# A change to a kernel

A Trainium2 kernel in raw Bass. Each change is traced through the code before it is run; then its result is given, and at the end why.

## The inputs

From the reference program:

~~~python
kernel_name = 'mk_gnn_resnorm_d4_gnn_r32_5c7e2c'
~~~

The reference program's inputs, by name, type and shape:

~~~text
x: float32 [3125, 96]
src: int32 [103125]
dst: int32 [103125]
edge_attr_96: float32 [103125, 96]
edge_weight: float32 [103125]
L0_gnn_weight: float32 [96, 96]
L0_gnn_bias: float32 [96]
L1_gnn_W1: float32 [96, 96]
L1_gnn_b1: float32 [96]
L1_gnn_W2: float32 [96, 96]
L1_gnn_b2: float32 [96]
L1_gnn_W3: float32 [96, 96]
L1_gnn_b3: float32 [96]
L2_gnn_W1: float32 [96, 96]
L2_gnn_b1: float32 [96]
L2_gnn_W2: float32 [96, 96]
L2_gnn_b2: float32 [96]
L2_gnn_gn1_w: float32 [96]
L2_gnn_gn1_b: float32 [96]
L2_gnn_gn1_a: float32 [96]
L2_gnn_gn2_w: float32 [96]
L2_gnn_gn2_b: float32 [96]
L2_gnn_gn2_a: float32 [96]
L3_gnn_Wq: float32 [96, 96]
L3_gnn_bq: float32 [96]
L3_gnn_Wk: float32 [96, 96]
L3_gnn_bk: float32 [96]
L3_gnn_We: float32 [96, 96]
L3_gnn_be: float32 [96]
L3_gnn_Wv: float32 [96, 96]
L3_gnn_bv: float32 [96]
~~~

## The kernel

This version passes the check below. Parts that the changes do not touch are left out, as marked.

~~~python
from contextlib import ExitStack
import numpy as np
import concourse.bass as bass
from concourse import mybir
F32 = mybir.dt.float32
BF16 = mybir.dt.bfloat16
I32 = mybir.dt.int32
ALU = mybir.AluOpType
ACT = mybir.ActivationFunctionType
AX = mybir.AxisListType
P = 128
HALF_P = P // 2
N = 3125
D = 96
# ... lines 15 to 17 left out
NT = -(-N // P)
NPAD = NT * P
LAST = N - (NT - 1) * P
COLS = 3136
BANK = 512
NB = -(-N // BANK)
BLOCKS = [(b * BANK, min(N, (b + 1) * BANK)) for b in range(NB)]
HALF = (NB // 2) * BANK
PB = 5
G = 8
NG = -(-E // (P * G))
ET = NG * G
EPAD = ET * P
DUMP = NPAD * COLS
# ... lines 32 to 36 left out
LANES = N // NT
# ... lines 38 to 43 left out
QPARTS = 3
Q_LANES = QPARTS * SPAN_Q
NQ = ET // Q4
SLOTS = 8
ROUNDS = NQ // SLOTS
ROWW = D + HEADS
# ... lines 50 to 56 left out
class Phase:
    def __init__(self, nc, stack, name):
        self.nc, self.stack, self.name, self.sems = nc, stack, name, []
# ... lines 60 to 63 left out
    def sb(self, name, shape, dt=F32):
        return self.stack.enter_context(self.nc.sbuf_tensor(f"{self.name}_{name}", shape, dt))
    def ps(self, name, shape):
        return self.stack.enter_context(self.nc.psum_tensor(f"{self.name}_{name}", shape, F32))
    def sem(self, name):
        self.sems.append(self.nc.alloc_semaphore(f"{self.name}_{name}"))
        return self.sems[-1]
# ... lines 71 to 90 left out
def build_adjacency(nc, key, dst_i, w_cols, src_flat, dst_flat, key_dram, dstf_dram, adj):
    ctx = ExitStack()
    with ctx:
        mem = Phase(nc, ctx, "build_adjacency")
        zero = mem.sb("zero", [P, COLS])
        w = mem.sb("w", [P, ET])
        rest = mem.sb("rest", [P, ET])
# ... lines 98 to 106 left out
        before = mem.sb("before", [P, P], BF16)
# ... lines 108 to 116 left out
        loaded = mem.sem("loaded")
# ... lines 118 to 121 left out
        consts_ready = mem.sem("consts_ready")
# ... lines 123 to 131 left out
        def _(sp):
# ... lines 133 to 138 left out
            def load(g, s):
                keys = key_dram[bass.ds(g * (G * P), G * P)].partition_broadcast(P)
                sp.dma_start(keyrow[:, s, :], keys).then_inc(row_landed[s], 16)
# ... lines 142 to 150 left out
        def _(act):
            act.wait_ge(zero_ready, 1)
            zeros = zero[:, :].unsqueeze(1).broadcast_to((P, 2, COLS))
            rows = adj[0:DUMP, :].rearrange("(t p c) two -> t p (c two)", p=P, c=COLS)
# ... lines 155 to 297 left out
def first_pass(nc, x_nm, adj, adj_count, adj_weight, x, agg):
    ctx = ExitStack()
    with ctx:
        mem = Phase(nc, ctx, "first_pass")
# ... lines 302 to 308 left out
        acc = mem.ps("acc", [P, NB * BANK])
        loaded = mem.sem("loaded")
# ... lines 311 to 319 left out
        rows = adj[0:DUMP, :].rearrange("(t p c) two -> t p c two", p=P, c=COLS)
# ... lines 321 to 323 left out
        def _(sp):
            sp.dma_start(x[:], x_nm).then_inc(loaded, 16)
            def load(t, s):
                sp.dma_start(pair[:, s], rows[bass.ds(t, 1)].squeeze(0)).then_inc(pair_landed[s], 16)
# ... lines 328 to 380 left out
        def _(dve):
# ... lines 382 to 405 left out
                for s in range(2):
                    scale(2 * i + s, s, i)
# ... lines 408 to 414 stand in the diff
        counts = mem.sb("counts", [P, NT, P], BF16)
        hot_lo = [mem.sb(f"hot_lo{s}", [P, 4, G, P], BF16) for s in range(2)]
# ... lines 417 to 438 left out
        rest_ready = mem.sem("rest_ready")
        piece_ready = mem.sem("piece_ready")
# ... lines 441 to 445 left out
        parts_ready = mem.sem("parts_ready")
        multiplied = mem.sem("multiplied")
# ... lines 448 to 453 stand in the diff
        tails_clear = mem.sem("tails_clear")
        overlap_clear = mem.sem("overlap_clear")
        folded = mem.sem("folded")
        odeg_ps = mem.sem("odeg_ps")
        odeg_ready = mem.sem("odeg_ready")
# ... lines 459 to 464 stand in the diff
            body(0, range(2, 4))
            for r in range(1, apart):
                body(r, range(4))
            if apart < LAST_ROUND:
                with eng.Fori(apart, LAST_ROUND) as r:
                    body(r, range(4))
# ... lines 471 to 476 stand in the diff
        def _(sp):
            sp.dma_start(x[0:LANES], x_lanes).then_inc(x_loaded, 16)
            for b in range(NT - 1):
                sp.wait_ge(block_done, b + 1)
# ... lines 481 to 495 stand in the diff
            nc.gpsimd.memset(nought[:], 0.0).then_inc(noughts_ready, 1)
            nc.gpsimd.memset(noughts[:], 0.0).then_inc(noughts_ready, 1)
            pool.wait_ge(hi_f_ready, 1)
            nc.gpsimd.memset(strip[:, :, :, slot(1)], 0.0).then_inc(strip_clear, 1)
            nc.gpsimd.memset(strip[:, :, :, slot(2).start:RING + REACH], 0.0).then_inc(strip_clear, 1)
            def clear(b, table, columns, done):
                nc.gpsimd.memset(strip[:, table, :, slot(b)][:, :, columns], 0.0).then_inc(done, 1)
            head, tail = slice(0, REACH), slice(REACH, LANES)
            for b in range(NT - 2):
                if b % SLOTS_B == 0:
                    pool.wait_ge(folded, b // SLOTS_B + 1)
                    nc.gpsimd.memset(strip[:, :, :, RING:RING + REACH], 0.0).then_inc(overlap_clear, 1)
                pool.wait_ge(converted, b + 1)
                clear(b, 0, head, heads_clear)
                pool.wait_ge(weights_stored[b % SLOTS_B], 16 * (b // SLOTS_B + 1))
# ... lines 511 to 516 stand in the diff
            nc.scalar.activation(lane_of[:], iota_i[:, 0:LANES + 1], ACT.Copy).then_inc(rows_ready, 1)
            act.wait_ge(rest_ready, 1)
            nc.scalar.activation(piece[:], parts[:, 2, :], ACT.Copy).then_inc(piece_ready, 1)
# ... lines 520 to 522 left out
            nc.scalar.activation(hi[:], hi_f[:], ACT.Copy).then_inc(hi_ready, 1)
            act.wait_ge(piece_ready, 1)
            nc.scalar.activation(parts[:, 1, :], piece[:], ACT.Copy).then_inc(middle_ready, 1)
            nc.scalar.activation(middle2[:], piece[:].unsqueeze(2).broadcast_to((P, ET, 2)), ACT.Copy).then_inc(middle_ready, 1)
            act.wait_ge(middle_ready, 1)
            def convert(r, n):
                if n == 0:
                    act.wait_ge(block_done, r - 1)
                    if reaches(r, 3):
                        act.wait_ge(counts_stored, 16 * (r - 2))
                some = slice(n * NT // 5, (n + 1) * NT // 5)
                done = nc.scalar.activation(counts[:, some, 0:LANES], strip[:, 0, some, bass.ds((r + 2) % SLOTS_B * LANES, LANES)], ACT.Copy)
                if n == 4:
                    done.then_inc(converted, 1)
            def body(r, batches):
                for k in batches:
                    g, s = 4 * r - 2 + k, k % 2
                    act.wait_ge(lo_ready, g + 1)
                    for j in range(G):
                        for part in range(2 if j < BY_ACT else 1):
                            done = nc.scalar.activation(hot_lo[s][:, 1 + part, j, :], hot_lo[s][:, 0, j, :], ACT.Copy,
                                                        scale=parts[:, part, bass.ds(g * G + j, 1)])
                        if j % 2 == 1:
                            done.then_inc(parts_ready, 1)
                            u = 4 * k + j // 2
                            if u in CONVERT_AT and reaches(r, 2):
                                convert(r, CONVERT_AT.index(u))
# ... lines 550 to 557 stand in the diff
            for k in range(54):
                nc.tensor.matmul(ps_four[k % 2][:, 0, 0:NT * REACH], nought[:], noughts[:], start=True, stop=True)
            def spots(g):
                why = "the first node of the place of a tile in the reach of its four, cut off at its end"
                _, at = nc.values_load_multi_w_load_instructions(in_reach[0:1, bass.ds(G * g, G)], engines=(mybir.EngineType.PE,), min_val=0,
# ... lines 563 to 592 left out
        def _(dve):
# ... lines 594 to 615 left out
            def places(g, s, half):
                n, m = PLACES // 2, G // 2
                table = place2[:, bass.ds(g * G + half * m, m), :].unsqueeze(2).broadcast_to((P, m, n, 2))
                row = place_of[:].rearrange("p (a two) -> p a two", two=2).unsqueeze(1).broadcast_to((P, m, n, 2))
# ... lines 620 to 631 left out
            def columns(g, n):
# ... lines 633 to 703 left out
            rounds(dve, body, LAST_ROUND)
            dve.wait_ge(odeg_ps, 1)
            nc.vector.tensor_scalar(ci[:], ps_odeg[:, 0:NT], 1.0, None, ALU.max).then_inc(odeg_ready, 1)
            dve.wait_ge(added, NQ)
            fold(LAST_ROUND + 1)
            dve.wait_ge(folded, (LAST_ROUND - 1) // SLOTS_B + 1)
# ... lines 710 to 716 stand in the diff
    W_SLOTS, C_SLOTS = 4, 4
    CHUNKS = NT // PB
    D3 = 3 * D
# ... lines 720 to 747 stand in the diff
        pos = mem.sb("pos", [P, NT])
        st = mem.sb("st", [P, 6])
# ... lines 750 to 754 left out
        mean5 = mem.sb("mean5", [P, PB])
        dif5 = mem.sb("dif5", [P, PB])
# ... lines 757 to 779 stand in the diff
        dis_max = mem.sem("dis_max")
        dis_sqrt = mem.sem("dis_sqrt")
# ... lines 782 to 800 left out
        hT_ready = mem.sem("hT_ready")
# ... lines 802 to 812 left out
        none_ready = mem.sem("none_ready")
        q_high = mem.sem("q_high")
        q_rest = mem.sem("q_rest")
        q_middle = mem.sem("q_middle")
# ... lines 817 to 825 stand in the diff
            return w_tab[c // 2][0:L].rearrange("p t c -> p (t c)")[:, at:at + PB * D3].rearrange("p (j d) -> p j d", d=D3)
        def count_job(j):
            return j // NT not in WEIGHTED
# ... lines 829 to 832 left out
        def chunk(c):
            return slice(PB * c, PB * (c + 1))
        def nodes(b):
# ... lines 836 to 842 stand in the diff
                    if n >= C_SLOTS:
                        before = n - C_SLOTS if n - C_SLOTS < NT else n - C_SLOTS + 3 * NT
                        sp.wait_ge(acc_done, before + 1)
                    sp.dma_start(c_tab[s][:].rearrange("p t c -> p (t c)"), c_blocks[j % NT]).then_inc(c_landed[s], 16)
                else:
                    n, s = w_index(j), w_index(j) % W_SLOTS
# ... lines 849 to 870 stand in the diff
            sp.dma_start(q3_dram[N:N + P, :], none_b[:]).then_inc(tables_stored, 16)
            for c in range(CHUNKS):
# ... lines 873 to 875 left out
                area = slice(PB * L * c, PB * L * (c + 1))
                sp.dma_start(kv_dram[area, :].rearrange("(t p) c -> p t c", p=L), kvq(c)[:, :, 0:2 * D]).then_inc(tables_stored, 16)
                if c < CHUNKS - 1:
# ... lines 879 to 888 stand in the diff
                pool.wait_ge(kvq_read[1], hi // 2)
                whole, left = kvq(c)[:, :, 2 * D:D3], rest[0][0:L]
                if c > 0:
                    pool.wait_ge(q3_ready, c)
                nc.gpsimd.tensor_copy(g3[0:L, chunk(c), 0:D], whole).then_inc(q_high, 1)
                pool.wait_ge(q_high, c + 1)
                nc.gpsimd.tensor_tensor(left, whole, g3[0:L, chunk(c), 0:D], ALU.subtract).then_inc(q_rest, 1)
                pool.wait_ge(q_rest, c + 1)
                nc.gpsimd.tensor_copy(g3[0:L, chunk(c), D:2 * D], left).then_inc(q_middle, 1)
                pool.wait_ge(q_middle, c + 1)
                nc.gpsimd.tensor_tensor(g3[0:L, chunk(c), 2 * D:D3], left, g3[0:L, chunk(c), D:2 * D], ALU.subtract).then_inc(q3_ready, 1)
        @block.scalar
        def _(act):
            def split(n, source):
                nc.scalar.copy(g3[0:L, chunk(n % CHUNKS), 0:D], source).then_inc(piece_ready, 1)
            def split_on(n):
                act.wait_ge(rest_ready, n + 1)
                nc.scalar.copy(g3[0:L, chunk(n % CHUNKS), D:2 * D], rest[n % 2][0:L]).then_inc(piece_ready, 1)
            for n in range(CHUNKS):
# ... lines 908 to 918 stand in the diff
            def first_g(b):
                act.wait_ge(x_ready, b + 1)
                if b == 0:
                    act.wait_ge(dis_ready, 1)
                nc.scalar.activation(g[0][0:L, b, :], x[0:L, b, :], ACT.Copy, scale=dis[0:L, b:b + 1]).then_inc(g_ready, 1)
            def out_copies(c):
                for t in range(PB * c, PB * (c + 1)):
                    if t % 2 == 0:
                        act.wait_ge(kvq_ps, t + 1)
                        nc.scalar.copy(kvq(c)[:, t - PB * c, :], ps_out[t % len(ps_out)][0:L, 0:D3]).then_inc(kvq_read[0], 1)
            def xT_copy(c):
                act.wait_ge(out_turned, c + 1)
                at = PB * c * L
                nc.scalar.copy(xT[0:D, at:at + 4 * L], acc[0][0:D, 0:4 * L])
                nc.scalar.copy(xT[0:D, at + 4 * L:at + PB * L], prod[0][0:D, 0:L]).then_inc(xT_ready, 1)
# ... lines 934 to 941 stand in the diff
                    else:
                        act.wait_ge(h_turned, c_index(j) + 1)
                        nc.scalar.copy(aggT[j % 2][0:D], turn[j % 2][0:D, 0:L]).then_inc(agg_ready, 1)
# ... lines 945 to 955 stand in the diff
                                first_g(late)
                    elif k == 3:
                        act.wait_ge(var_ready, NT + b + 1)
                        nc.scalar.activation(sd[:], mv[:, 1:2], ACT.Sqrt, bias=eps[:, 0:1]).then_inc(sd_ready, 1)
                        act.wait_ge(x_turned, b + 1)
                        nc.scalar.copy(feat[1][:, nodes(b)], turn[j % 2][0:D, 0:L]).then_inc(feat_ready, 1)
                    elif k > 3:
                        act.wait_ge(prod_done, j + 1)
                        nc.scalar.copy(feat[k % 2][:, nodes(b)], prod[j % 2][0:D, 0:L]).then_inc(prod_copied, 1)
                if k > 3:
# ... lines 966 to 969 left out
                    def relu(c):
                        area = slice(c * PB * L, (c + 1) * PB * L)
# ... lines 972 to 995 left out
        def _(pe):
            def turned(j):
                if count_job(j):
# ... lines 999 to 1001 left out
                    nc.tensor.transpose(turn[j % 2][0:D, 0:L], h[j % 2][0:L, :], ident[0:L, 0:L]).then_inc(h_turned, 1)
# ... lines 1003 to 1009 stand in the diff
                        pe.wait_ge(prod_copied, j - 2 - 4 * NT + 1)
# ... lines 1011 to 1016 stand in the diff
                    rows_in = D + (k == 0)
                    nc.tensor.matmul(out[0:L, 0:D], aggT[j % 2][0:rows_in], wsb[k][:], start=True, stop=True).then_inc(prod_done, 1)
            def x_turn(j):
                if j // NT == 3:
# ... lines 1021 to 1024 left out
                    nc.tensor.transpose(turn[j % 2][0:D, 0:L], x[0:L, b, :], ident[0:L, 0:L]).then_inc(x_turned, 1)
            def main(j, t):
                k, b = divmod(j, NT)
                if k in WEIGHTED:
# ... lines 1029 to 1033 left out
                    return nc.tensor.matmul(acc[j % 2][0:D, 0:L], g[(k - 1) % 2][0:L, t, :], w_tab[s][0:L, t, :], start=t == 0, stop=t == NT - 1)
                s = c_index(j) % C_SLOTS
                if t == 0:
                    pe.wait_ge(c_landed[s], 16 * (c_index(j) // C_SLOTS + 1))
                if b == 0:
                    if k == 0 and t % PB == 0:
                        pe.wait_ge(g3_ready, t // PB + 1)
                    if k == 4:
# ... lines 1042 to 1049 stand in the diff
                    if count_job(j - 2):
                        pe.wait_ge(sums_read, c_index(j - 2) + 1)
                    else:
                        pe.wait_ge(agg_ready, j - 2 + 1)
                for t in range(NT):
# ... lines 1055 to 1071 stand in the diff
                            turned(j - 1)
                        if t == at[1 if count_job(j - 1) else 0]:
# ... lines 1074 to 1118 left out
        def _(dve):
            def column(a, b):
                return a[0:L, b:b + 1]
            def spread(a, c):
                return a[0:L, chunk(c)].unsqueeze(2).broadcast_to((L, PB, D))
            def split(n, source):
                dve.wait_ge(piece_ready, 2 * n + 1)
                nc.vector.tensor_tensor(rest[n % 2][0:L], source, g3[0:L, chunk(n % CHUNKS), 0:D], ALU.subtract).then_inc(rest_ready, 1)
            def split_on(n):
                dve.wait_ge(piece_ready, 2 * n + 2)
# ... lines 1129 to 1167 stand in the diff
                if c_index(j) >= 2:
# ... lines 1169 to 1175 stand in the diff
                else:
                    nc.vector.reduce_sum(h[j % 2][0:L], pieces, axis=AX.X).then_inc(sums_read, 1)
                    dve.drain()
                    dve.sem_inc(h_ready, 1)
# ... lines 1180 to 1191 left out
            def finish(j):
# ... lines 1193 to 1209 left out
                nc.vector.tensor_copy(g3[0:L, b, 0:D], x[0:L, b, :])
                dve.drain()
                nc.vector.tensor_tensor(z[0:L], x[0:L, b, :], g3[0:L, b, 0:D], ALU.subtract)
                dve.drain()
# ... lines 1214 to 1219 stand in the diff
                nc.vector.memset(pos[:], 1.0)
                dve.drain()
                nc.vector.tensor_scalar(pos[0:L], dis[0:L], 0.0, None, ALU.is_gt)
                nc.vector.tensor_scalar(dis[0:L], dis[0:L], 1e-30, None, ALU.max)
                dve.drain()
                dve.sem_inc(dis_max, 1)
# ... lines 1226 to 1256 left out
            def residual(i, c):
                area = slice(c * PB * L, (c + 1) * PB * L)
# ... lines 1259 to 1287 left out
            def out_copies(c):
                for t in range(PB * c, PB * (c + 1)):
                    if t % 2 == 1:
                        dve.wait_ge(kvq_ps, t + 1)
                        nc.vector.tensor_copy(kvq(c)[:, t - PB * c, :], ps_out[t % len(ps_out)][0:L, 0:D3]).then_inc(kvq_read[1], 1)
# ... lines 1293 to 1296 left out
            sums(0)
            for j in range(1, NT):
# ... lines 1299 to 1305 stand in the diff
                finish(j)
                dve.drain()
# ... lines 1308 to 1343 left out
def first_layer_out(nc, ws, biases, ident, adj_weight, x, agg, w_deg, eps):
    ctx = ExitStack()
    with ctx:
        mem = Phase(nc, ctx, "first_layer_out")
# ... lines 1348 to 1354 left out
        no_in = mem.sb("no_in", [P, NT])
        cj = mem.sb("cj", [P, NT])
# ... lines 1357 to 1359 left out
        acc = mem.ps("acc", [P, NB * BANK])
        small = mem.ps("small", [P, NT, 2])
        loaded = mem.sem("loaded")
# ... lines 1363 to 1371 left out
        cj_max = mem.sem("cj_max")
        cj_sqrt = mem.sem("cj_sqrt")
# ... lines 1374 to 1378 left out
        def _(sp):
# ... lines 1380 to 1383 left out
            rest = adj_weight[N - LAST:N, N - LAST:N]
# ... lines 1385 to 1452 left out
def convolutions(nc, adj_count, adj_weight, weights, rows, columns, ident, x, w_deg, eps):
    W_PASSES, C_PASSES = 3, 2
# ... lines 1455 to 1457 left out
    with ctx:
        mem = Phase(nc, ctx, "convolutions")
# ... lines 1460 to 1465 left out
        wsb = [mem.sb(f"cw{k}", [D, D]) for k in range(W_PASSES + C_PASSES)]
# ... lines 1467 to 1470 left out
        pos = mem.sb("pos", [P, NT])
# ... lines 1472 to 1474 left out
        gst = mem.sb("gst", [D, NB, 6])
        gmv = mem.sb("gmv", [D, 2])
        gs = mem.sb("gs", [D, 8])
        acc = mem.ps("acc2", [P, NB * BANK])
        loaded = mem.sem("loaded")
# ... lines 1480 to 1494 left out
        hT_ready = mem.sem("hT_ready")
# ... lines 1496 to 1500 left out
        PASSES = W_PASSES + C_PASSES
        tables = [adj_weight] * W_PASSES + [adj_count] * C_PASSES
        @block.sync
        def _(sp):
# ... lines 1505 to 1510 left out
            def load(k, i, j):
                tile = tables[k].rearrange("(t p) c -> t p c", p=P)[bass.ds(SLOTS * i + j, 1)].squeeze(0)
                sp.dma_start(table[:, j, 0:N], tile[:, 0:N]).then_inc(table_landed[j], 16)
# ... lines 1514 to 1697 left out
        mem = Phase(nc, ctx, "examine_edges")
# ... lines 1699 to 1854 left out
def attention_tables(nc, kvq_w, kvq_b, kv_dram, q_dram, ident, x):
    ctx = ExitStack()
    with ctx:
        mem = Phase(nc, ctx, "attention_tables")
# ... lines 1859 to 1862 left out
        acc = mem.ps("acc3", [P, 4 * BANK])
        loaded = mem.sem("loaded")
# ... lines 1865 to 1869 left out
        tables_stored = mem.sem("tables_stored")
# ... lines 1871 to 1918 left out
def attention_windowed(nc, attr_T, we, src_i, rel, minus_node, first_node, dstf_dram, kv_dram, q3_dram, ident, x, eps, out):
    BANKS = 3
    ctx = ExitStack()
    with ctx:
        mem = Phase(nc, ctx, "attention_windowed")
# ... lines 1924 to 1950 left out
        loaded = mem.sem("loaded")
# ... lines 1952 to 1975 left out
        L = LANES
# ... lines 1977 to 1980 left out
        def _(sp):
# ... lines 1982 to 1984 left out
            def load(i, s):
                q = SLOTS * i + s
                if reaches(q, SLOTS):
                    sp.wait_ge(far_ready, q - SLOTS + 1)
                    sp.wait_ge(eq_ready, q - SLOTS + 1)
                sp.dma_start(attr[0:D, s, :], attr_T[:, bass.ds(q * (Q4 * P), Q4 * P)]).then_inc(edges_landed[s], 16)
                sp.dma_start(drow[:, s, :], dstf_dram[bass.ds(q * (Q4 * P), Q4 * P)].partition_broadcast(Q_LANES)).then_inc(edges_landed[s], 16)
                at = sp.value_load(first_node[0:1, bass.ds(q, 1)], min_val=0, max_val=N)
                sp.dma_start(q_rows[:, s, :], q3_rows[bass.ds(at * QPARTS, Q_LANES), :]).then_inc(edges_landed[s], 16)
# ... lines 1994 to 2225 left out
def attention_general(nc, attr_T, we, src_i, dst_i, dstf_dram, kv_dram, q_dram, sums_dram, total):
    ctx = ExitStack()
    with ctx:
        mem = Phase(nc, ctx, "attention_general")
# ... lines 2230 to 2233 left out
        before = mem.sb("abefore", [P, P])
# ... lines 2235 to 2254 left out
        loaded = mem.sem("loaded")
        consts_ready = mem.sem("consts_ready")
# ... lines 2257 to 2274 left out
        def _(sp):
            sp.dma_start(wes[:], we).then_inc(loaded, 16)
            sp.wait_ge(attr_ones, 1)
            def load(q, s, first=False):
                if not first:
                    sp.wait_ge(prep_ready, q - 1)
                    sp.wait_ge(e_ready, q - 1)
                sp.dma_start(attr[0:D, s, :], attr_T[:, bass.ds(q * (Q4 * P), Q4 * P)]).then_inc(edges_landed[s], 16)
                sp.dma_start(drow[:, s, :], dstf_dram[bass.ds(q * (Q4 * P), Q4 * P)].partition_broadcast(P)).then_inc(edges_landed[s], 16)
# ... lines 2284 to 2449 left out
        mem = Phase(nc, ctx, "attention_out")
# ... lines 2451 to 2484 left out
def build(nc, a):
    def dram(name, shape):
        return nc.dram_tensor(name, shape, F32).ap()
# ... lines 2488 to 2492 left out
    kv_dram = dram("kv_dram", [NPAD, 2 * D])
    q_dram = dram("q_dram", [Q_ROWS, D])
    sums_dram = [dram(f"sums_dram{i}", [ACC_ROWS, ROWW]) for i in range(NACC)]
    q3_dram = nc.dram_tensor("q3_dram", [N + P, QPARTS * D], BF16).ap()
    w_blocks = dram("w_blocks", [NT, P, NT * LANES])
    c_blocks = nc.dram_tensor("c_blocks", [NT, P, NT * P], BF16).ap()
    columns = [a[f"L2_gnn_{k}"] for k in ("b1", "gn1_w", "gn1_b", "gn1_a", "b2", "gn2_w", "gn2_b", "gn2_a")]
    with (
        nc.sbuf_tensor("ident", [P, P], F32) as ident,
        nc.sbuf_tensor("eps", [P, 2], F32) as eps,
        nc.sbuf_tensor("src_i", [P, ET], I32) as src_i,
        nc.sbuf_tensor("dst_i", [P, ET], I32) as dst_i,
        nc.sbuf_tensor("rel", [P, ET], F32) as rel,
        nc.sbuf_tensor("minus_node", [P, NQ], F32) as minus_node,
        nc.sbuf_tensor("first_node", [1, NQ], I32) as first_node,
        nc.sbuf_tensor("in_reach", [1, ET], I32) as in_reach,
        nc.sbuf_tensor("is_sorted", [1, 1], I32) as is_sorted,
        nc.sbuf_tensor("key", [P, ET], F32) as key,
# ... lines 2511 to 2516 stand in the diff
        parts = until_added.enter_context(nc.sbuf_tensor("parts", [P, 4, ET], F32))
        hi_f = until_added.enter_context(nc.sbuf_tensor("hi_f", [P, ET], F32))
        ring_col = until_added.enter_context(nc.sbuf_tensor("ring_col", [1, NQ], I32))
        examine_edges(nc, src_i, dst_i, a["dst_cols"], a["src_cols"], a["dst_flat"], a["w_cols"], dstf_dram, key, dst_f, rel, minus_node, first_node,
                      in_reach, is_sorted, parts, hi_f, ring_col, strip, ident, eps)
# ... lines 2522 to 2533 stand in the diff
            build_adjacency(nc, key, dst_i, a["w_cols"], a["src_flat"], a["dst_flat"], key_dram, dstf_dram, adj)
            with nc.sbuf_tensor("w_deg", [P, NT], F32) as w_deg:
                with nc.sbuf_tensor("agg", [P, NPAD], F32) as agg:
                    first_pass(nc, a["x_nm"], adj, adj_count, adj_weight, x, agg)
                    first_layer_out(nc, a["L0_gnn_weight"], a["L0_gnn_bias"], ident, adj_weight, x, agg, w_deg, eps)
# ... lines 2539 to 2542 left out
                with nc.sbuf_tensor("total_all", [P, NT, ROWW], F32) as total:
# ... lines 2544 to 2584 left out
~~~

## The check

Each version is built for the chip and then run in the instruction-level simulator with its race detector on. The run must end, and the outputs must be finite and agree with the reference within bounds. A version can fail by a data race, a semaphore race, a deadlock, NaN or inf, wrong values, a read of memory that it has not written, or a refusal by the build. The simulator fills memory that was never written with NaN and refuses most reads of bytes that still belong to an earlier tile.

## Change 1, to the kernel above

~~~diff
--- before.py
+++ after.py
@@ -408,7 +408,8 @@
             scale(NT - 1, 0, NT // 2)
             dve.wait_ge(tiles_done, NT)
             nc.vector.tensor_copy(agg[0:D + 2, HALF:N], acc[0:D + 2, HALF:N])
-def add_edges(nc, key, dst_f, ring_col, in_reach, parts, hi_f, strip, x_lanes, ident, ci, x, w_blocks, c_blocks, last_stored):
+def add_edges(nc, key, dst_f, ring_col, in_reach, parts, hi_f, strip, x_lanes, ident, ci, x, w_blocks, c_blocks, last_stored,
+              first_table, first_landed):
     ctx = ExitStack()
     with ctx:
         mem = Phase(nc, ctx, "add_edges")
@@ -448,6 +449,7 @@
         added = mem.sem("added")
         block_done = mem.sem("block_done")
         converted = mem.sem("converted")
+        last_converted = mem.sem("last_converted")
         weights_stored = [mem.sem(f"weights_stored{q}") for q in range(SLOTS_B)]
         counts_stored = mem.sem("counts_stored")
         heads_clear = mem.sem("heads_clear")
@@ -459,6 +461,7 @@
         osd_ready = mem.sem("osd_ready")
         block = ctx.enter_context(nc.Block())
         LAST_ROUND = NT
+        last_counts = hot_lo[1][:].rearrange("p v g c -> p (v g c)")[:, 0:NT * P].rearrange("p (t c) -> p t c", c=P)
         BY_ACT = G // 2
         CONVERT_AT = (5, 7, 8, 10, 11)
         def rounds(eng, body, apart):
@@ -471,6 +474,9 @@
             body(LAST_ROUND, range(NG - (4 * LAST_ROUND - 2)))
         def slot(q):
             return slice((q % SLOTS_B) * LANES, (q % SLOTS_B + 1) * LANES)
+        def last_part(n):
+            some = slice(n * NT // 5, (n + 1) * NT // 5)
+            return last_counts[:, some, 0:LANES], strip[:, 0, some, slot(NT - 1)]
         def is_last(g):
             return isinstance(g, int) and g == NG - 1
         @block.sync
@@ -481,15 +487,15 @@
                 sp.dma_start(w_blocks[b].rearrange("p (t c) -> p t c", c=LANES), strip[:, 1, :, slot(b)]).then_inc(weights_stored[b % SLOTS_B], 16)
                 sp.wait_ge(converted, b + 1)
                 sp.dma_start(c_blocks[b], counts[:].rearrange("p t c -> p (t c)")).then_inc(counts_stored, 16)
+                if b == NT - 3:
+                    sp.wait_ge(counts_stored, 16)
+                    sp.dma_start(first_table[:].rearrange("p t c -> p (t c)"), c_blocks[0]).then_inc(first_landed, 16)
             for q in range(SLOTS_B):
                 sp.wait_ge(weights_stored[q], 16 * -(-(NT - 1 - q) // SLOTS_B))
             sp.wait_ge(counts_stored, 16 * (NT - 1))
             sp.wait_ge(x_loaded, 16)
-            b = NT - 1
-            sp.wait_ge(block_done, b + 1)
-            sp.dma_start(w_blocks[b].rearrange("p (t c) -> p t c", c=LANES), strip[:, 1, :, slot(b)]).then_inc(last_stored, 16)
-            sp.wait_ge(converted, b + 1)
-            sp.dma_start(c_blocks[b], counts[:].rearrange("p t c -> p (t c)")).then_inc(last_stored, 16)
+            sp.wait_ge(last_converted, 5)
+            sp.dma_start(c_blocks[NT - 1], last_counts.rearrange("p t c -> p (t c)")).then_inc(last_stored, 16)
         @block.gpsimd
         def _(pool):
             nc.gpsimd.iota(iota_i[:], pattern=[[1, PLACES]], base=0, channel_multiplier=0).then_inc(iota_ready, 1)
@@ -511,6 +517,8 @@
                 clear(b, 1, head, heads_clear)
                 clear(b, 0, tail, tails_clear)
                 clear(b, 1, tail, tails_clear)
+            pool.wait_ge(block_done, NT)
+            nc.gpsimd.tensor_copy(*last_part(4)).then_inc(last_converted, 1)
         @block.scalar
         def _(act):
             act.wait_ge(iota_ready, 1)
@@ -550,8 +558,9 @@
             rounds(act, body, 3)
             act.wait_ge(odeg_ready, 1)
             nc.scalar.activation(ci[:], ci[:], ACT.Sqrt).then_inc(osd_ready, 1)
-            for n in range(5):
-                convert(LAST_ROUND + 1, n)
+            act.wait_ge(block_done, NT)
+            for n in (0, 1):
+                nc.scalar.copy(*last_part(n)).then_inc(last_converted, 1)
         @block.tensor
         def _(pe):
             pe.wait_ge(noughts_ready, 2)
@@ -710,7 +719,11 @@
             finish(LAST_ROUND + 1)
             dve.wait_ge(osd_ready, 1)
             nc.vector.reciprocal(ci[:], ci[:])
-def graph_layers(nc, w_blocks, c_blocks, weights, rows, columns, kvq_w, kvq_b, kv_dram, q3_dram, ident, ci, x, eps, last_stored):
+            dve.wait_ge(block_done, NT)
+            for n in (2, 3):
+                nc.vector.tensor_copy(*last_part(n)).then_inc(last_converted, 1)
+def graph_layers(nc, w_blocks, c_blocks, weights, rows, columns, kvq_w, kvq_b, kv_dram, q3_dram, ident, ci, x, eps, last_stored,
+                 strip, first_table, first_landed):
     PASSES = 6
     JOBS = PASSES * NT
     WEIGHTED = (1, 2, 3)
@@ -720,28 +733,21 @@
     ctx = ExitStack()
     with ctx:
         mem = Phase(nc, ctx, "graph_layers")
-        w_tab = [mem.sb(f"w_tab{s}", [P, NT, LANES]) for s in range(W_SLOTS)]
-        feat = [mem.sb(f"feat{s}", [D, N]) for s in range(2)]
-        g = [mem.sb(f"g{s}", [P, NT, D]) for s in range(2)]
-        wrow = mem.sb("wrow", [NT, NT, LANES])
-        gst = mem.sb("gst", [D, NT, 6])
+        c_tab = [first_table] + [mem.sb(f"c_tab{s}", [P, NT, P], BF16) for s in range(1, C_SLOTS)]
+        g3 = mem.sb("g3", [P, NT, D3 + 2], BF16)
+        y5 = [mem.sb(f"y5_{s}", [P, PB, D]) for s in range(2)]
+        rest = [mem.sb(f"rest{s}", [P, PB, D]) for s in range(2)]
         h = [mem.sb(f"h{s}", [P, D]) for s in range(2)]
         y = [mem.sb(f"y{s}", [P, D]) for s in range(2)]
         z = mem.sb("z", [P, D])
         aggT = [mem.sb(f"aggT{s}", [D + 1, LANES]) for s in range(2)]
         no_msg = [mem.sb(f"no_msg{s}", [P, D]) for s in range(2)]
-        c_tab = [mem.sb(f"c_tab{s}", [P, NT, P], BF16) for s in range(C_SLOTS)]
-        g3 = mem.sb("g3", [P, NT, D3], BF16)
-        crow = mem.sb("crow", [NT, NT, LANES], BF16)
-        rest = [mem.sb(f"rest{s}", [P, PB, D]) for s in range(2)]
         wkvq = mem.sb("wkvq", [D + 1, D3])
         none = mem.sb("none", [P, 2 * D])
         none_b = mem.sb("none_b", [P, QPARTS * D], BF16)
         wsb = [mem.sb(f"w{k}", [D + (k == 0), D]) for k in range(PASSES)]
         bias_row = [None] + [mem.sb(f"b{k}", [P, D]) for k in range(1, 4)]
         cols = mem.sb("cols", [D, 8])
-        one_b = mem.sb("one_b", [NT, 1], BF16)
-        one_f = mem.sb("one_f", [NT, 1])
         no_in = mem.sb("no_in", [P, NT])
         cj = mem.sb("cj", [P, NT])
         dis = mem.sb("dis", [P, NT])
@@ -757,23 +763,30 @@
         var5 = mem.sb("var5", [P, PB])
         sd5 = mem.sb("sd5", [P, PB])
         shift5 = mem.sb("shift5", [P, PB])
-        y5 = [mem.sb(f"y5_{s}", [P, PB, D]) for s in range(2)]
+        w_tab = [mem.sb(f"w_tab{s}", [P, NT, LANES]) for s in range(W_SLOTS)]
+        g = [mem.sb(f"g{s}", [P, NT, D]) for s in range(2)]
+        wrow = mem.sb("wrow", [NT, NT, LANES])
+        wsum = mem.sb("wsum", [NT, LANES])
+        feat = [mem.sb(f"feat{s}", [D, N]) for s in range(2)]
+        gst = mem.sb("gst", [D, NT, 6])
         acc = [mem.ps(f"acc{s}", [P, BANK]) for s in range(2)]
         turn = [mem.ps(f"turn{s}", [P, BANK]) for s in range(2)]
         prod = [mem.ps(f"prod{s}", [P, BANK]) for s in range(2)]
         deg = [mem.ps(f"deg{s}", [P, BANK]) for s in range(2)]
         ps_out = [deg[0], deg[1], acc[1], prod[1]]
         loaded = mem.sem("loaded")
-        crow_loaded = mem.sem("crow_loaded")
+        first_loaded = mem.sem("first_loaded")
         wrow_loaded = mem.sem("wrow_loaded")
         consts_ready = mem.sem("consts_ready")
         w_landed = [mem.sem(f"w_landed{s}") for s in range(W_SLOTS)]
-        c_landed = [mem.sem(f"c_landed{s}") for s in range(C_SLOTS)]
+        c_landed = [first_landed] + [mem.sem(f"c_landed{s}") for s in range(1, C_SLOTS)]
         rest_ready = mem.sem("rest_ready")
         piece_ready = mem.sem("piece_ready")
         g3_ready = mem.sem("g3_ready")
         g_ready = mem.sem("g_ready")
-        in_ps = mem.sem("in_ps")
+        column_ready = mem.sem("column_ready")
+        no_in_ready = mem.sem("no_in_ready")
+        wsum_ready = mem.sem("wsum_ready")
         w_deg_ps = mem.sem("w_deg_ps")
         cj_max = mem.sem("cj_max")
         cj_sqrt = mem.sem("cj_sqrt")
@@ -817,9 +830,10 @@
         q3_ready = mem.sem("q3_ready")
         last_q3_ready = mem.sem("last_q3_ready")
         tables_stored = mem.sem("tables_stored")
-        mem.sems.append(last_stored)
+        mem.sems.extend((last_stored, first_landed))
         block = ctx.enter_context(nc.Block())
         L = LANES
+        W_DEG_AT = 17
         xT = w_tab[3][:].rearrange("p t c -> p (t c)")
         def kvq(c):
             at = (c % 2) * PB * D3
@@ -836,7 +850,6 @@
             return slice(L * b, L * (b + 1))
         @block.sync
         def _(sp):
-            c_rows = c_blocks[:, L + 1, :].rearrange("b (t c) -> t b c", c=P)[:, :, 0:L]
             def load(j):
                 if count_job(j):
                     n, s = c_index(j), c_index(j) % C_SLOTS
@@ -849,22 +862,28 @@
                     if n >= W_SLOTS:
                         sp.wait_ge(acc_done, j - W_SLOTS + 1)
                     sp.dma_start(w_tab[s][:].rearrange("p t c -> p (t c)"), w_blocks[j % NT]).then_inc(w_landed[s], 16)
-            load(0)
-            sp.dma_start(crow[:, 0:NT - 1, :], c_rows[:, 0:NT - 1, :]).then_inc(crow_loaded, 16)
             load(1)
-            for k in range(PASSES):
+            sp.dma_start(wsb[0][0:D], weights[0]).then_inc(first_loaded, 16)
+            sp.dma_start(wsb[0][D:D + 1], rows[0].unsqueeze(0)).then_inc(first_loaded, 16)
+            load(2)
+            load(3)
+            for k in range(1, PASSES):
                 sp.dma_start(wsb[k][0:D], weights[k]).then_inc(loaded, 16)
-            sp.dma_start(wsb[0][D:D + 1], rows[0].unsqueeze(0)).then_inc(loaded, 16)
             for k in range(1, 4):
                 sp.dma_start(bias_row[k][:], rows[k].partition_broadcast(P)).then_inc(loaded, 16)
             for k in range(8):
                 sp.dma_start(cols[:, k:k + 1], columns[k].unsqueeze(1)).then_inc(loaded, 16)
             sp.dma_start(wkvq[0:D, :], kvq_w).then_inc(loaded, 16)
             sp.dma_start(wkvq[D:D + 1, :], kvq_b).then_inc(loaded, 16)
-            sp.wait_ge(last_stored, 32)
-            sp.dma_start(crow[:, NT - 1, :], c_rows[:, NT - 1, :]).then_inc(crow_loaded, 16)
-            sp.dma_start(wrow[:], w_blocks[:, L + 1, :].rearrange("b (t c) -> t b c", c=L)).then_inc(wrow_loaded, 16)
-            for j in range(2, JOBS):
+            last_weights = strip[:, 1, :, 0:L]
+            for j in range(4, 4 + 5):
+                load(j)
+                some = chunk(j - 4)
+                sp.dma_start(w_blocks[NT - 1].rearrange("p (t c) -> p t c", c=L)[:, some, :], last_weights[:, some, :]).then_inc(last_stored, 16)
+            load(9)
+            sp.wait_ge(last_stored, 16 * 6)
+            sp.dma_start(wrow[:], w_blocks[:, L + 1, :].rearrange("b (t c) -> b t c", c=L)).then_inc(wrow_loaded, 16)
+            for j in range(10, JOBS):
                 load(j)
             sp.wait_ge(none_ready, 2)
             sp.dma_start(kv_dram[N:NPAD, :], none[0:NPAD - N, :]).then_inc(tables_stored, 16)
@@ -879,10 +898,21 @@
                     sp.wait_ge(q3_ready, c + 1)
                 else:
                     sp.wait_ge(last_q3_ready, 1)
-                sp.dma_start(q3_dram[area, :].rearrange("(t p) c -> p t c", p=L), g3[0:L, chunk(c), :]).then_inc(tables_stored, 16)
+                sp.dma_start(q3_dram[area, :].rearrange("(t p) c -> p t c", p=L), g3[0:L, chunk(c), 0:D3]).then_inc(tables_stored, 16)
             sp.wait_ge(tables_stored, 16 * (2 + 2 * CHUNKS))
         @block.gpsimd
         def _(pool):
+            nc.gpsimd.memset(g3[:, :, D3:D3 + 2], 1.0).then_inc(column_ready, 1)
+            def scaled(c):
+                if c >= 2:
+                    pool.wait_ge(piece_ready, 2 * (c - 2) + 1)
+                    pool.wait_ge(rest_ready, c - 1)
+                nc.gpsimd.tensor_tensor(y5[c % 2][0:L], x[0:L, chunk(c), :], ci[0:L, chunk(c)].unsqueeze(2).broadcast_to((L, PB, D)),
+                                        ALU.mult).then_inc(hT_ready, 1)
+            for c in range(CHUNKS):
+                scaled(c)
+            nc.gpsimd.memset(none[:], 0.0).then_inc(none_ready, 1)
+            nc.gpsimd.memset(none_b[:], 0.0).then_inc(none_ready, 1)
             for c in range(CHUNKS - 1):
                 hi = PB * (c + 1)
                 pool.wait_ge(kvq_read[0], (hi + 1) // 2)
@@ -908,11 +938,11 @@
                 act.wait_ge(hT_ready, n + 1)
                 split(n, y5[n % 2][0:L])
                 split_on(n)
-            act.wait_ge(cj_max, 1)
-            nc.scalar.activation(cj[:], cj[:], ACT.Sqrt).then_inc(cj_sqrt, 1)
             def own_rows(b):
+                act.wait_ge(cj_max, b + 1)
+                nc.scalar.activation(cj[0:L, b:b + 1], cj[0:L, b:b + 1], ACT.Sqrt).then_inc(cj_sqrt, 1)
+                act.wait_ge(no_in_ready, b + 1)
                 nc.scalar.activation(no_msg[b % 2][0:L], x[0:L, b, :], ACT.Copy, scale=no_in[0:L, b:b + 1]).then_inc(no_msg_ready, 1)
-            own_rows(0)
             def deviation(b):
                 act.wait_ge(var_ready, b + 1)
                 nc.scalar.activation(sd[:], mv[:, 1:2], ACT.Sqrt, bias=eps[:, 0:1]).then_inc(sd_ready, 1)
@@ -934,8 +964,8 @@
             for k in range(PASSES):
                 for b in range(NT):
                     j = k * NT + b
-                    if j < NT - 1:
-                        own_rows(j + 1)
+                    if k == 0:
+                        own_rows(b)
                     if k in WEIGHTED:
                         act.wait_ge(acc_done, j + 1)
                         nc.scalar.copy(aggT[j % 2][0:D], acc[j % 2][0:D, 0:L]).then_inc(agg_ready, 1)
@@ -945,11 +975,12 @@
                     if k == 0:
                         if b > 0:
                             deviation(b - 1)
-                        if b == 2:
+                        if b == W_DEG_AT:
                             act.wait_ge(dis_max, 1)
                             nc.scalar.activation(dis[:], dis[:], ACT.Sqrt).then_inc(dis_sqrt, 1)
-                        if b > 2:
-                            first_g(b - 3)
+                        if b > W_DEG_AT:
+                            for late in range(min(4 * (b - W_DEG_AT - 1), b - 3), min(4 * (b - W_DEG_AT), b - 2)):
+                                first_g(late)
                         if b == NT - 1:
                             deviation(b)
                             for late in range(b - 2, NT):
@@ -1003,7 +1034,9 @@
             def product(j):
                 k, b = divmod(j, NT)
                 if j == 0:
-                    pe.wait_ge(loaded, 16 * (PASSES + 4 + 8 + 2))
+                    pe.wait_ge(first_loaded, 32)
+                if j == NT:
+                    pe.wait_ge(loaded, 16 * (PASSES - 1 + 3 + 8 + 2))
                 pe.wait_ge(agg_ready, j + 1)
                 if j >= 2:
                     if (j - 2) // NT > 3:
@@ -1011,6 +1044,8 @@
                     else:
                         pe.wait_ge(prod_read, j - 2 + 1)
                 out = prod[j % 2]
+                if j == 0:
+                    pe.wait_ge(consts_ready, 1)
                 if k > 3:
                     nc.tensor.matmul(out[0:D, 0:L], wsb[k][:], aggT[j % 2][0:D], start=True, stop=True).then_inc(prod_done, 1)
                 else:
@@ -1042,8 +1077,9 @@
                         pe.wait_ge(g3_ready, CHUNKS + t + 1)
                     if k == 5 and t % PB == 0:
                         pe.wait_ge(g3_ready, CHUNKS + NT + t // PB + 1)
-                return nc.tensor.matmul(acc[j % 2][:, 0:D3], c_tab[s][0:L, t, :], g3[0:L, t, :], start=t == 0, stop=t == NT - 1)
-            pe.wait_ge(consts_ready, 1)
+                width = D3 + (k == 0)
+                return nc.tensor.matmul(acc[j % 2][:, 0:width], c_tab[s][0:L, t, :], g3[0:L, t, 0:width], start=t == 0, stop=t == NT - 1)
+            pe.wait_ge(column_ready, 1)
             for j in range(JOBS):
                 k, b = divmod(j, NT)
                 if j >= 2:
@@ -1055,17 +1091,10 @@
                     last = main(j, t)
                     if t == NT - 1:
                         last.then_inc(acc_done, 1)
-                    if j == 0 and t == NT - 1:
-                        pe.wait_ge(crow_loaded, 32)
-                        for i in range(NT):
-                            row = nc.tensor.matmul(deg[0][0:L, i:i + 1], crow[:, i, :], one_b[:], start=True, stop=True)
-                        row.then_inc(in_ps, 1)
-                    if j == 2 and t == 3:
-                        pe.wait_ge(wrow_loaded, 16)
-                        for i in range(NT):
-                            row = nc.tensor.matmul(deg[1][0:L, i:i + 1], wrow[:, i, :], one_f[:], start=True, stop=True)
-                        row.then_inc(w_deg_ps, 1)
-                    at = (8, 16) if count_job(j) else (6, 10)
+                    if j == W_DEG_AT and t == 23:
+                        pe.wait_ge(wsum_ready, 5)
+                        nc.tensor.transpose(deg[1][0:L, 0:NT], wsum[:], ident[0:NT, 0:NT]).then_inc(w_deg_ps, 1)
+                    at = (6, 10) if not count_job(j) else (11, 19) if k == 0 else (8, 16)
                     fresh = b == 0 and k in (4, 5)
                     if j >= 1 and not (b == 0 and k == 5):
                         if t == at[0] and count_job(j - 1):
@@ -1129,39 +1158,16 @@
                 nc.vector.tensor_tensor(g3[0:L, chunk(n % CHUNKS), 2 * D:D3], rest[n % 2][0:L], g3[0:L, chunk(n % CHUNKS), D:2 * D],
                                         ALU.subtract).then_inc(g3_ready, 1)
                 dve.drain()
-            nc.vector.memset(none[:], 0.0).then_inc(none_ready, 1)
-            nc.vector.memset(none_b[:], 0.0).then_inc(none_ready, 1)
-            for s in range(2):
-                nc.vector.memset(aggT[s][D:D + 1, :], 1.0)
-            nc.vector.memset(one_b[:], 1.0)
-            nc.vector.memset(one_f[:], 1.0)
-            dve.drain()
-            dve.sem_inc(consts_ready, 1)
-            def scaled(c):
-                nc.vector.tensor_tensor(y5[c % 2][0:L], x[0:L, chunk(c), :], spread(ci, c), ALU.mult).then_inc(hT_ready, 1)
-            scaled(0)
             for c in range(CHUNKS):
-                dve.drain()
-                if c + 1 < CHUNKS:
-                    scaled(c + 1)
+                dve.wait_ge(hT_ready, c + 1)
                 split(c, y5[c % 2][0:L])
                 if c > 0:
                     split_on(c - 1)
+            for s in range(2):
+                nc.vector.memset(aggT[s][D:D + 1, :], 1.0)
+            dve.drain()
+            dve.sem_inc(consts_ready, 1)
             split_on(CHUNKS - 1)
-            dve.wait_ge(in_ps, 1)
-            dve.wait_ge(last_stored, 32)
-            nc.vector.tensor_scalar(pos[0:L], deg[0][0:L, 0:NT], 0.0, None, ALU.is_gt)
-            nc.vector.tensor_scalar(no_in[0:L], deg[0][0:L, 0:NT], 0.0, None, ALU.is_le)
-            nc.vector.memset(cj[:], 1.0)
-            dve.drain()
-            nc.vector.tensor_scalar(cj[0:L], deg[0][0:L, 0:NT], 1.0, None, ALU.max)
-            dve.drain()
-            dve.sem_inc(cj_max, 1)
-            dve.wait_ge(cj_sqrt, 1)
-            nc.vector.reciprocal(cj[0:L], cj[0:L])
-            dve.drain()
-            nc.vector.tensor_tensor(cj[0:L], cj[0:L], pos[0:L], ALU.mult)
-            dve.drain()
             def sums(j):
                 b = j % NT
                 dve.wait_ge(acc_done, j + 1)
@@ -1169,7 +1175,12 @@
                     dve.wait_ge(h_turned, c_index(j) - 1)
                 pieces = acc[j % 2][0:L, 0:D3].rearrange("p (k c) -> p c k", k=3)
                 if j < NT:
+                    in_degree = acc[j % 2][0:L, D3:D3 + 1]
+                    nc.vector.tensor_scalar(column(cj, b), in_degree, 1.0, None, ALU.max).then_inc(cj_max, 1)
+                    nc.vector.tensor_scalar(column(no_in, b), in_degree, 0.0, None, ALU.is_le).then_inc(no_in_ready, 1)
                     nc.vector.reduce_sum(z[0:L], pieces, axis=AX.X).then_inc(sums_read, 1)
+                    dve.wait_ge(cj_sqrt, b + 1)
+                    nc.vector.reciprocal(column(cj, b), column(cj, b))
                     dve.drain()
                     dve.wait_ge(no_msg_ready, b + 1)
                     nc.vector.scalar_tensor_tensor(h[j % 2][0:L], z[0:L], column(cj, b), no_msg[j % 2][0:L], ALU.mult, ALU.add).then_inc(h_ready, 1)
@@ -1214,6 +1225,10 @@
                 nc.vector.tensor_copy(g3[0:L, b, D:2 * D], z[0:L])
                 dve.drain()
                 nc.vector.tensor_tensor(g3[0:L, b, 2 * D:D3], z[0:L], g3[0:L, b, D:2 * D], ALU.subtract).then_inc(g3_ready, 1)
+            def weight_sums(n):
+                dve.wait_ge(wrow_loaded, 16)
+                some = slice(n * L // 5, (n + 1) * L // 5)
+                nc.vector.reduce_sum(wsum[:, some], wrow[:, :, some].rearrange("b t c -> b c t"), axis=AX.X).then_inc(wsum_ready, 1)
             def degrees():
                 dve.wait_ge(w_deg_ps, 1)
                 nc.vector.tensor_scalar(dis[0:L], deg[1][0:L, 0:NT], 1.0, None, ALU.add)
@@ -1299,7 +1314,9 @@
                 sums(j)
                 finish(j - 1)
                 dve.drain()
-                if j == 2:
+                if W_DEG_AT - 6 <= j < W_DEG_AT - 1:
+                    weight_sums(j - W_DEG_AT + 6)
+                if j == W_DEG_AT:
                     degrees()
             finish(NT - 1)
             for j in range(NT, 4 * NT):
@@ -2511,6 +2528,7 @@
         nc.sbuf_tensor("dst_f", [P, ET], F32) as dst_f,
         nc.sbuf_tensor("ci", [P, NT], F32) as ci,
         nc.sbuf_tensor("x", [P, NT, D], F32) as x,
+        nc.sbuf_tensor("first_table", [P, NT, P], BF16) as first_table,
         ExitStack() as until_added,
     ):
         strip = until_added.enter_context(nc.sbuf_tensor("strip", [P, 2, NT, RING + REACH], F32))
@@ -2522,12 +2540,15 @@
         in_order = nc.values_load(is_sorted[0:1, 0:1], min_val=0, max_val=1)
         with nc.If(in_order == 1):
             last_stored = nc.alloc_semaphore("last_stored")
-            add_edges(nc, key, dst_f, ring_col, in_reach, parts, hi_f, strip, a["x_lanes"], ident, ci, x, w_blocks, c_blocks, last_stored)
+            first_landed = nc.alloc_semaphore("first_landed")
+            add_edges(nc, key, dst_f, ring_col, in_reach, parts, hi_f, strip, a["x_lanes"], ident, ci, x, w_blocks, c_blocks, last_stored,
+                      first_table, first_landed)
             until_added.close()
             graph_layers(nc, w_blocks, c_blocks,
                          [a[k] for k in ("L0_gnn_weight", "L1_gnn_W1", "L1_gnn_W2", "L1_gnn_W3", "L2_gnn_W1", "L2_gnn_W2")],
                          [a[k] for k in ("L0_gnn_bias", "L1_gnn_b1", "L1_gnn_b2", "L1_gnn_b3")], columns, a["kvq_w"], a["kvq_b"],
-                         kv_dram, q3_dram, ident, ci, x, eps, last_stored)
+                         kv_dram, q3_dram, ident, ci, x, eps, last_stored,
+                         strip, first_table, first_landed)
             attention_windowed(nc, a["attr_T"], a["we"], src_i, rel, minus_node, first_node, dstf_dram, kv_dram, q3_dram,
                                ident, x, eps, a["out"])
         with nc.Else():
~~~

### Trace

1. Hunks in order.
- `add_edges` takes `first_table` and `first_landed`.
- New semaphore `last_converted`.
- `last_counts` is a bf16 view of the first 3200 elements of `hot_lo[1]`; `last_part(n)` pairs five tiles of it with `strip` table 0.
- SP: at b == 22 it loads `c_blocks[0]` into `first_table`; the last weights store moves out; the last counts store reads `last_counts`.
- Pool converts part 4, Act 0 and 1, DVE 2 and 3.
- `graph_layers`: new tensor order, `g3` widened to 290, `wsum` added, `crow`, `one_b`, `one_f` gone, `c_tab[0] = first_table`, `c_landed[0] = first_landed`.
- SP: load order, `first_loaded`, five stores from `strip`, `wrow` as [b, t, c].
- Pool: ones column, `scaled`, `none` memsets.
- Act: `own_rows` per block, `first_g` delayed to `W_DEG_AT` = 17.
- PE: split waits, 289 columns in pass 0, transpose of `wsum`.
- DVE: in-degree per block, `weight_sums`, `degrees` at j == 17.
- `build`: `first_table` is allocated before `strip`.

2. Is `last_counts` free when it is written? It is 25*128 = 3200 of 4*8*128 = 4096 elements. All three writers wait `block_done` NT. DVE passes `dve.wait_ge(added, NQ)` before the final fold and finish, so PE has finished with the hot tiles. Parts are tiles 0-4, 5-9, 10-14, 15-19, 20-24, disjoint. Increments are 1+2+2 = 5, matching `sp.wait_ge(last_converted, 5)`. Columns 125-127 keep finite one-hot products; they reach only accumulator partitions 125-127, and `sums` reads `[0:L]`. Closed.

3. Which slot is block 24? `convert` uses `(r + 2) % SLOTS_B` for block r-2, so SLOTS_B divides 4; 24 mod 4 = 0 and `strip[:, 1, :, 0:L]` is slot(24). Pool's clears run over `range(NT - 2)` and stop at block 22, so slot 0 is not cleared after block 24 is folded.

4. Early load of `c_blocks[0]`. `wait_ge(counts_stored, 16)` stands where several stores have run. Could another store's increments meet it? `convert` waits `counts_stored` at 16*(r-2) before rewriting `counts`, so stores are strictly serial, and at b = 22 stores 0-21 have landed. The DMA warning of the Trainium skill about two in-flight DMAs on one semaphore does not bite. PE waits `c_landed[0]` at 16 before reading; job 4's reload waits `acc_done` 1 and brings it to 32. Closed.

5. Riskiest place: `strip` is read by DMA after `until_added.close()`. Which new tensors lie over it? The read covers table 1, which starts 25*(RING+REACH)*4 bytes into `strip`. With RING = 500 that is 50000 + 100*REACH. `ps_four[...][:, 0, 0:NT * REACH]` in one matmul bounds REACH at 20 (512 columns), giving at most 52000. REACH itself is left out.

6. Bytes before `w_tab`: three `c_tab` 19200; `g3` 14500; `y5` 3840; `rest` 3840; `h`, `y`, `z` 1920; `aggT` 1000; `no_msg` 768; `wkvq` 1152; `none` 768; `none_b` 576; six weights 2304; three biases 1152; `cols` 32. Sum 51052. Then `no_in`, `cj`, `dis`, `pos` 400, `st` 24, a few small ones left out, and five PB tensors 100: about 51.7 KB, or about 52064 if each is rounded to 32 bytes. With REACH = 20 all up to `st` lie below table 1. `w_tab` (50000) and `g` (19200) lie across it. With a smaller REACH, `st` would be at risk; that line is left out.

7. When are the overlying tensors written? `w_tab` from load(25), after `sp.wait_ge(last_stored, 16 * 6)`: one counts store plus five weight stores, 96. `g[0]` is written by Act after `dis_ready`, behind `dis_max`, `w_deg_ps`, `wsum_ready`, `wrow_loaded`, hence after the 96. The PB tensors appear to serve later normalisation. `wrow` itself is loaded after the 96; `feat` is written from pass 3 on, so it is also safe over `last_counts`. Table 0, under `c_tab` and `g3`, has no reader left. Ordered.

8. Scaled rows on Pool. `y5[c % 2]` is rewritten after `piece_ready` 2(c-2)+1 (Act's read) and `rest_ready` c-1 (DVE's read). For c = 4: 5 and 3, matching Act's split(2) and DVE's split(2). DVE's `split_on(c-1)` reads `rest` written by DVE, but `piece_ready` 2n+2 comes from Act after `rest_ready` n+1, so the producer has completed. Closed.

9. Ones column. Pool writes columns 288-289 and PE waits `column_ready`. Width 289 fp32 is 1156 bytes, inside one bank. The accumulated column is the sum over source lanes and tiles of counts, the in-degree. For in-degree 0, `cj` = 1 and `z` = 0, so dropping `pos` from it changes nothing. `g3` writers stop at D3, and the q3 store is cut to `0:D3`.

10. Per-block handshake: DVE writes `cj` (b+1), Act roots it after `cj_max` b+1, DVE takes the reciprocal after `cj_sqrt` b+1, drains, then waits `no_msg_ready`. `no_msg[b % 2]` is overwritten only after `cj_max` b+1, issued after the drained use for b-2. PE reuses `acc` after `sums_read`, incremented by the third reader; the VectorE queue is strict FIFO, so that increment also covers the two earlier reads.

11. Any cycle? Act iteration b-1 needs h_turned(b-1), made by PE in job b at t = 11 from h_ready; and deviation(b-2), made by finish(b-2) before sums(b). No dependence on sums(b). At b = 17 Act waits `dis_max`, DVE gives it after sums(17) and finish(16), and the transpose ran in job 17 at t = 23. `weight_sums` at j = 11..15 gives 5 increments. SP's `wrow` needs only acc_done 6 before it. No cycle.

12. `first_g`: b = 18 does 0-3, 19 does 4-7, 20 does 8-11, 21 does 12-15, 22 does 16-19, 23 does 20, 24 does 21, then 22-24. All 25 once, each after its finish.

13. Constants. `loaded` now collects 5+3+8+2 = 18, equal to `PASSES - 1 + 3 + 8 + 2`. `first_loaded` 32 is two DMAs. `consts_ready` is waited before the first product, where the ones row of `aggT` is first read. `wsum` [25,125] transposes into `deg[1][0:L, 0:NT]` with a 25x25 identity; summing [b, t, c] over t equals the old ones product. Pool touches only SBUF.

14. Space: `first_table` adds 6400 bytes during `add_edges` and the Else branch, while `graph_layers` loses `crow` (6250). The totals cannot be formed.

15. Weighing: no printed line yields a fault. The riskiest new access is the DMA from `strip` after its release, closed by `sp.wait_ge(last_stored, 16 * 6)` and the tensor order. What remains is a few bytes of layout, the space in the other phases, and any unseen wait on `loaded`. The forecast is that it passes.

Verdict before the run: it passes the check (chance of passing: 71 in 100).

### Result

The version passed the check. It also gave the right result on a Trainium2 chip.

## Why change 1 passed

A near version read memory that it had not written, or went out of bounds:

~~~text
RuntimeError: Attempt to read data for sbuf tensor graph_layers_g0 (id: 113) accessed memory that's potentially conflicting with
  - parts (line 2535, 
~~~

From that version to this one:

~~~diff
--- before.py
+++ after.py
@@ -980,5 +980,5 @@
                             nc.scalar.activation(dis[:], dis[:], ACT.Sqrt).then_inc(dis_sqrt, 1)
                         if b > W_DEG_AT:
-                            for late in range(4 * (b - W_DEG_AT - 1), min(4 * (b - W_DEG_AT), b - 2)):
+                            for late in range(min(4 * (b - W_DEG_AT - 1), b - 3), min(4 * (b - W_DEG_AT), b - 2)):
                                 first_g(late)
                         if b == NT - 1:
~~~

Pass 1 reads all 25 blocks of `g[0]` through `g[(k - 1) % 2][0:L, t, :]`, so `first_g` must run once per block. The change moves these calls behind `W_DEG_AT` = 17 and catches up four at a time, but a block may only be scaled after its `finish`, hence the cap `b - 2`.

With `range(min(4 * (b - W_DEG_AT - 1), b - 3), min(4 * (b - W_DEG_AT), b - 2))`:
- b = 18 to 22 gives blocks 0-19.
- b = 23 gives 20.
- b = 24 gives 21.
- The tail `range(b - 2, NT)` gives 22-24.

The near version starts at `4 * (b - W_DEG_AT - 1)`. At b = 23 it still gives 20, but at b = 24 the range is 24 to 22, which is empty, so block 21 is never written. Its message names `graph_layers_g0` and memory conflicting with `parts`: `g` lies where the released `parts` lay, and those bytes of `g` still belong to the older tensor. The message does not name the reading instruction; likely it is the pass-1 matmul at t = 21.

The rule, that every block read must first be written under its new name, comes from the check and the message. The `b - 3` in the lower bound makes each range begin where the previous capped one ended.

The trace in hindsight. The forecast was right. Step 12 decided it: it ran the capped ranges for b = 18 to 24 and found all 25 blocks once, which is exactly the point where the near version loses block 21. 

Steps 5 and 6 rested on left-out values (REACH, and some small tensors), and step 7 guessed the use of the PB tensors. Step 15 ranked the DMA from the released `strip` as riskiest; the pass settles at the build that the space in step 14 holds and in the simulator that this layout does, and the right result on the chip agrees. The near run shows that the lower bound of the `first_g` range was an equally sharp edge.

To carry over. When delayed work is caught up in batches capped by what is ready, list the range of every trip to the end and check that each starts where the capped one before it stopped, so that every block the next pass reads is written.
